# A change to a kernel

A Trainium2 kernel in raw Bass. Each change is traced through the code before it is run; then its result is given, and at the end why.

## The inputs

From the reference program:

~~~python
kernel_name = 'mk_conv_preact_d2_conv_nchw512_r2_d25f9b'
_drawn_inputs = setup_inputs
def setup_inputs(seed: int=0):
    np.random.seed(seed)
    _w = jnp.asarray
    def _rec_inputs():
        import jax
        import jax.numpy as jnp
        _gk = jax.random.key(seed)
        x = -0.0001546 + 1 * jax.random.normal(jax.random.fold_in(_gk, 1), (8, 256, 64, 64), jnp.float32)
        return x
    x = _rec_inputs()
    def _L0_conv_setup():
        import jax, jax.numpy as jnp
        import numpy as np
        WS = 8
        SHIFT = 4
        HEADS = 16
        key = jax.random.key(seed)
        k1, k2, k3 = jax.random.split(key, 3)
        x = jax.random.normal(k1, (16, 256, 64, 64), dtype=jnp.float32)
        w = jax.random.normal(k2, (HEADS, WS * WS, WS * WS), dtype=jnp.float32) * 0.02
        b = jax.random.normal(k3, (HEADS, WS * WS), dtype=jnp.float32) * 0.02
        return {'x': x, 'w': w, 'b': b}
    _L0_conv_all = _L0_conv_setup()
    _L0_conv_in = {k: v for k, v in _L0_conv_all.items() if k in ('w', 'b')}
    del _L0_conv_all
    def _L1_conv_setup():
        import jax, jax.numpy as jnp
        from jax import lax
        import numpy as np
        DIM = 8
        BN_EPS = 1e-05
        ATT_EPS = 1e-15
        key = jax.random.key(seed)
        ks = jax.random.split(key, 6)
        B, C, H, W = (2, 256, 64, 64)
        total_dim = 256
        c3 = 3 * total_dim
        x = jax.random.normal(ks[0], (B, C, H, W), dtype=jnp.float32)
        w_qkv = jax.random.normal(ks[1], (c3, C), dtype=jnp.float32) * 0.02
        w_dw = jax.random.normal(ks[2], (c3, 1, 5, 5), dtype=jnp.float32) * 0.05
        w_pw = jax.random.normal(ks[3], (c3, 8, 1, 1), dtype=jnp.float32) * 0.1
        w_proj = jax.random.normal(ks[4], (256, 2 * total_dim), dtype=jnp.float32) * 0.02
        bn_gamma = jnp.ones((256,), jnp.float32)
        bn_beta = jnp.zeros((256,), jnp.float32)
        bn_mean = jnp.zeros((256,), jnp.float32)
        bn_var = jnp.ones((256,), jnp.float32)
        return {'x': x, 'w_qkv': w_qkv, 'w_dw': w_dw, 'w_pw': w_pw, 'w_proj': w_proj, 'bn_gamma': bn_gamma, 'bn_beta': bn_beta, 'bn_mean': bn_mean, 'bn_var': bn_var}
    _L1_conv_all = _L1_conv_setup()
    _L1_conv_in = {k: v for k, v in _L1_conv_all.items() if k in ('w_qkv', 'w_dw', 'w_pw', 'w_proj', 'bn_gamma', 'bn_beta', 'bn_mean', 'bn_var')}
    del _L1_conv_all
    return {'x': x, 'L0_conv_w': _L0_conv_in['w'], 'L0_conv_b': _L0_conv_in['b'], 'L1_conv_w_qkv': _L1_conv_in['w_qkv'], 'L1_conv_w_dw': _L1_conv_in['w_dw'], 'L1_conv_w_pw': _L1_conv_in['w_pw'], 'L1_conv_w_proj': _L1_conv_in['w_proj'], 'L1_conv_bn_gamma': _L1_conv_in['bn_gamma'], 'L1_conv_bn_beta': _L1_conv_in['bn_beta'], 'L1_conv_bn_mean': _L1_conv_in['bn_mean'], 'L1_conv_bn_var': _L1_conv_in['bn_var']}
def setup_inputs(seed=0):
    import zlib
    import numpy as np
    out = dict(_drawn_inputs(seed))
    spreads = {'L1_conv_bn_gamma': (1.0, 0.6),
     'L1_conv_bn_beta': (0.0, 0.1),
     'L1_conv_bn_mean': (0.0, 0.1),
     'L1_conv_bn_var': (1.0, 0.6)}
    factors = {'L0_conv_b': 2.844,
     'L1_conv_w_qkv': 8.0,
     'L1_conv_w_dw': 8.0,
     'L1_conv_w_pw': 8.0,
     'L1_conv_w_proj': 8.0}
    for name, (base, spread) in spreads.items():
        noise = np.random.default_rng([zlib.crc32(name.encode()), seed]).standard_normal(out[name].shape)
        drawn = base * np.exp(spread * noise) if base else spread * noise
        out[name] = jnp.asarray(drawn.astype(out[name].dtype))
    for name, factor in factors.items():
        out[name] = (out[name] * factor).astype(out[name].dtype)
    return out
~~~

## The kernel

This version passes the check below. Parts that the changes do not touch are left out, as marked.

~~~python
from contextlib import ExitStack
import concourse.bass as bass
from concourse import mybir
F32 = mybir.dt.float32
F32R = mybir.dt.float32r
ALU = mybir.AluOpType
ACT = mybir.ActivationFunctionType
AX = mybir.AxisListType
P = 128
B, C, H, W = 8, 256, 64, 64
CT = C // P
GN_CH = 8
GN_EPS = 1e-5
WS, SHIFT, MIX_HEADS = 8, 4, 16
MIX_CH = C // MIX_HEADS
# ... lines 16 to 19 left out
GROUPS = WIN_ROWS // WR
GP = WR * PAIRS
FILLS = (GP + 1) // 2
D = 8
AH = 32
HT = P // D
QT = 6
NB = 16
PBK = NB + 1
PN = PBK * PBK
NPH = 16
POS = NB * NB
TAP = 8
BN_EPS = 1e-5
ATT_EPS = 1e-15
KT = 4
VW = P + 1
def at_least(eng, sem, value):
    if isinstance(value, int) and value <= 0:
        return
    eng.wait_ge(sem, value)
class Own:
    def __init__(self, eng, start):
        self.eng, self.start = eng, start
    def wait_ge(self, sem, value):
        if not isinstance(value, int):
            self.eng.wait_ge(self.start, 1)
        self.eng.wait_ge(sem, value)
# ... lines 48 to 54 left out
        self.eng, self.sem, self.base, self.n = eng, sem, 0, 0
# ... lines 56 to 61 left out
        last = dve.bn_stats(bst[:, ct, k, :], x[:, ct, 512 * k:512 * k + 512])
# ... lines 63 to 104 left out
    sem = {n: sem_of(f"{tag}_{n}") for n in ("moments", "group_sum", "var", "std", "scale", "scaled", "chain")}
    return T, sem
def make_constants(nc, ctx, two_phases, K):
    def sb(name, shape, dt=F32):
        return ctx.enter_context(nc.sbuf_tensor(name, shape, dt))
    K["ident"] = sb("ident", [P, P])
# ... lines 111 to 113 left out
    K["x_stored"] = [[ctx.enter_context(nc.semaphore(f"x_stored{i}_{g}")) for g in range(GROUPS)] for i in range(2)]
    K["taps_out"] = ctx.enter_context(nc.semaphore("taps_out"))
    K["taps_sorted"] = ctx.enter_context(nc.semaphore("taps_sorted"))
    K["pw_raw"] = sb("pw_raw", [P, QT, D])
    K["bn"] = {n: sb(f"bn_{n}", [P, CT]) for n in ("gamma", "beta", "mean", "var", "ve", "std", "r0", "t1", "t2", "t3",
# ... lines 119 to 124 stand in the diff
    K["gavg"] = two_phases.enter_context(nc.sbuf_tensor("gavg", [P, P], F32))
    K["images"] = [two_phases.enter_context(nc.sbuf_tensor(f"image{i}", [P, CT, H * W], F32)) for i in range(2)]
    K["w_qkv"] = two_phases.enter_context(nc.sbuf_tensor("wq_raw", [P, QT, C], F32))
    done = K["const_done"] = ctx.enter_context(nc.semaphore("const_done"))
# ... lines 129 to 151 left out
def window_mixing(nc, K, x_in, w_mix, b_mix, w_qkv, w_dw, x1_dram, taps_dram):
    with ExitStack() as ctx:
        def sb(name, shape, dt=F32):
            return ctx.enter_context(nc.sbuf_tensor(name, shape, dt))
        def psum(name, shape):
            return ctx.enter_context(nc.psum_tensor(name, shape, F32))
        def sem(name):
            return ctx.enter_context(nc.semaphore(name))
# ... lines 160 to 172 left out
        bias = sb("mix_bias", [P, MIX_HEADS])
# ... lines 174 to 191 left out
        x_loaded = [[sem(f"x_loaded{i}_{g}") for g in range(GROUPS)] for i in range(2)]
# ... lines 193 to 225 left out
            def load(b, i, par):
                for g in range(GROUPS):
                    y0, y1 = LOAD_ROWS[g]
                    at_least(pool, x_stored[par][g], 16 * i)
                    pool.dma_start(x[par][:, :, W * y0:W * y1],
                                   x_in[b, :, :, :].rearrange("(t p) h w -> p t (h w)", p=P)[:, :, W * y0:W * y1])\
                        .then_inc(x_loaded[par][g], 16)
# ... lines 233 to 379 left out
        def _(dve):
# ... lines 381 to 407 left out
            def add_bias(b, g, par, between={}):
                for hp in range(MIX_HEADS // 2):
# ... lines 410 to 418 left out
                    bb = bias[:, 2 * hp:2 * hp + 2].unsqueeze(2).unsqueeze(3).broadcast_to([P, 2, GP, MIX_CH])
                    dve.tensor_tensor(out, src, bb, ALU.add).then_inc(m_taken, 1)
            def add_row(b, g, par, r):
                img = x[par][:, :, :].rearrange("p t (h w) -> p t h w", w=W)
# ... lines 423 to 441 left out
            def body(i, last_body):
                for par in range(2):
# ... lines 444 to 448 left out
                    image, Tn, mvn, nsn = norm_of(b + 1)
# ... lines 450 to 453 left out
                    add_bias(b, 1, par, between)
                    add_bias(b, 2, par, {2 + 2 * r: (lambda r=r: add_row(b, 1, par, r)) for r in range(WR)})
# ... lines 456 to 462 stand in the diff
        def psum(name, shape):
            return ctx.enter_context(nc.psum_tensor(name, shape, F32))
        def sem(name):
            return ctx.enter_context(nc.semaphore(name))
        NCH = 8
        TILES = (2, 4, 3, 5, 0, 1)
        x1 = K["images"]
        xn = sb("xn", [P, 2, CT, 512])
        xh = sb("xh", [P, 2, CT, 512], F32R)
        xl = sb("xl", [P, 2, CT, 512], F32R)
        w_raw = K["w_qkv"]
        wh = sb("wqh", [P, CT, QT * P], F32R)
# ... lines 475 to 480 stand in the diff
        diag = sb("pdiag", [P, 2, P])
        bst = sb("pbst", [P, CT, 8, 6])
        mv = K["p_mv"]
        T, ns = K["p_norm"]
        o_ps = psum("o_ps", [P, 3, 512])
# ... lines 486 to 490 left out
        x_loaded = [sem(f"x1_loaded{i}") for i in range(2)]
        xn_ready, x_free = sem("pxn_ready"), sem("px_free")
        xh_ready, xl_ready = sem("xh_ready"), sem("xl_ready")
# ... lines 494 to 500 stand in the diff
        counted = sem("p_counted")
        def place(n):
            return 2 * (n // 4) + n % 2
        def image(i, par):
            if isinstance(i, int) and i == 0:
                return B - 2 + par
            return 2 * i + par - 2
        def uses(n):
            return sum(place(m) == place(n) for m in range(n))
        def inside(t, n):
            c = place(n)
            return stage[:, c, t, :, :].rearrange("p a (y x) -> p a y x", x=PBK)[:, :, c // 2:c // 2 + NB, c % 2:c % 2 + NB]
        def dense(ap):
            return ap.rearrange("p (a y x) -> p a y x", a=2, x=NB)
        block = ctx.enter_context(nc.Block())
        @block.sync
        def _(sp):
            for t in range(QT):
                rows = w_pw.rearrange("(h k o) c y x -> k h o (c y x)", k=3, o=D)[t // 2, HT * (t % 2):HT * (t % 2) + HT, :, :]
                sp.dma_start(K["pw_raw"][:, t, :], rows).then_inc(K["pw_loaded"], 16)
            with nc.allow_non_contiguous_dma(reason="256 values each"):
                for n, v in bn_in.items():
                    sp.dma_start(K["bn"][n][:, :], v.rearrange("(t p) -> p t", p=P)).then_inc(K["bn_loaded"], 16)
            sp.wait_ge(K["taps_out"], 16 * QT)
            for p in range(NPH):
                src = taps_dram.rearrange("t (h c) p n -> p c (t h) n", c=D)[p, :, :, :]
                sp.dma_start(sorted_dram[D * p:D * p + D, :, :], src).then_inc(K["taps_sorted"], 16)
            for par in range(2):
                for g in range(GROUPS):
                    sp.wait_ge(K["x_stored"][par][g], 16 * (B // 2))
            own = Own(sp, w_loaded)
            def body(i, last):
                for par in range(2):
                    b = 2 * i + par
                    for n in range(NCH):
                        c = place(n)
                        p0 = 4 * ((n // 2 + 2) % 4) + 2 * ((n + 1) % 2)
                        own.wait_ge(staged, NCH * b + n + 1)
                        for t in (2, 4, 3, 5):
                            sp.dma_start(qkv_dram[P * t:P * t + P, p0:p0 + 2, image(i, par), :], stage[:, c, t, :, :])\
                                .then_inc(stored[c], 16)
                        own.wait_ge(q_ready, NCH * b + n + 1)
                        own.wait_ge(q_ready_v, NCH * b + n + 1)
# ... lines 544 to 549 stand in the diff
        @block.gpsimd
        def _(pool):
            pool.memset(vT[:, :, :, P:VW], 1.0).then_inc(zeroed, 1)
            pool.memset(stage[:, 0:2, :, :, :], 0.0).then_inc(zeroed, 1)
            pool.wait_ge(zeroed, 3)
            def body(i, last_body):
                for par in range(2):
                    b = 2 * i + par
                    for n in range(NCH):
                        pool.wait_ge(kv_ready, 2 * (NCH * b + n + 1))
                        pool.wait_ge(kv_ready_v, 2 * (NCH * b + n + 1))
                        stage_free(pool, b, n)
                        pool.tensor_tensor(tick[:, n % 4:n % 4 + 1], K["ident"][:, 0:1], K["ident"][:, 1:2], ALU.add)
# ... lines 563 to 568 stand in the diff
            for f in range(3):
                act.wait_ge(w_turned, f + 1)
                act.activation(wh[:, :, P * 2 * f:P * 2 * f + 2 * P], t_ps[:, f % 2, :].rearrange("p (c m) -> p c m", c=CT),
                               ACT.Copy).then_inc(w_split, 1)
                act.wait_ge(w_split, 2 * f + 2)
            def split(b, n, par):
# ... lines 575 to 577 left out
                py, px = n // 2, 2 * (n % 2)
                for ct in range(CT):
                    src = x1[par][:, ct, :].rearrange("p (y py x px) -> p py px y x", py=4, x=NB, px=4)[:, py, px:px + 2, :, :]
# ... lines 581 to 584 left out
                if n == NCH - 1:
                    act.activation(T["used"][:, 0:1], T["nb"][:, 0:1], ACT.Copy).then_inc(ns["scaled"], 1)
                at_least(act, o_full, QT * (NCH * b + n - 1))
                act.activation(xh[:, n % 2, :, :], xn[:, n % 2, :, :], ACT.Copy).then_inc(xh_ready, 1)
            def body(i, last_body):
                for par in range(2):
                    b = 2 * i + par
                    split(b, 0, par)
                    for n in range(NCH):
# ... lines 594 to 596 left out
                        def key(u):
# ... lines 598 to 601 left out
                            act.activation(kv[:, n % 2, 2 * u, :], o_ps[:, (2 * u) % 3, :], ACT.Copy).then_inc(kv_ready, 1)
# ... lines 603 to 610 left out
                        act.wait_ge(o_full, o0 + 5)
                        if isinstance(b, int) and b == 0 and n == 0:
                            act.wait_ge(zeroed, 3)
                        stage_free(act, b, n)
                        act.activation(inside(0, n), dense(o_ps[:, 1, :]), ACT.Copy).then_inc(q_ready, 1)
                        turned(1)
                        if n == 6 and not (last_body and par == 1):
                            norm_std(act, b + 1, T, ns)
                    if not last_body:
                        act.wait_ge(x_free, b + 1)
                        for g in range(GROUPS):
                            act.wait_ge(K["x_stored"][par][g], 16 * (B // 2))
                        act.dma_start(x1[par][:, :, :], x1_dram[b, :, :].rearrange("(t p) n -> p t n", p=P))\
                            .then_inc(x_loaded[par], 16)
# ... lines 625 to 699 left out
        def _(dve):
# ... lines 701 to 719 left out
            def split(b, n):
                dve.wait_ge(xh_ready, NCH * b + n + 1)
                dve.tensor_tensor(xl[:, n % 2, :, :], xn[:, n % 2, :, :], xh[:, n % 2, :, :].bitcast(F32),
                                  ALU.subtract).then_inc(xl_ready, 1)
            def body(i, last_body):
                for par in range(2):
                    b = 2 * i + par
                    nxt = not (last_body and par == 1)
                    npar, ni = (1, i) if par == 0 else (0, i + 1)
                    split(b, 0)
                    for n in range(NCH):
                        if n + 1 < NCH:
                            split(b, n + 1)
                        if n == NCH - 1:
                            dve.wait_ge(xn_ready, NCH * (b + 1))
                            dve.tensor_copy(T["t1"][:, 0:1], K["ident"][:, 0:1]).then_inc(x_free, 1)
                        o0 = QT * (NCH * b + n)
                        for u in range(2):
# ... lines 738 to 743 left out
                            dve.tensor_copy(vT[:, u, :, 0:P], t_ps[:, 1, :].rearrange("p (a c) -> p a c", a=4))\
                                .then_inc(v_turned, 1)
                        dve.wait_ge(o_full, o0 + 6)
                        stage_free(dve, b, n)
                        dve.tensor_copy(inside(1, n), dense(o_ps[:, 2, :])).then_inc(q_ready_v, 1)
                        if nxt and 2 <= n < 6:
                            moments(b + 1, npar, ni, n - 2)
                        if nxt and n == 6:
                            scale(b + 1)
                    dve.wait_ge(vk_full, NCH * (b + 1))
                    at = bass.ds(image(i, par), 1)
# ... lines 755 to 766 left out
def convolved_heads(nc, K, w_proj, sorted_dram, qkv_dram, yq_dram):
    with ExitStack() as ctx:
        def sb(name, shape, dt=F32):
            return ctx.enter_context(nc.sbuf_tensor(name, shape, dt))
        def psum(name, shape):
            return ctx.enter_context(nc.psum_tensor(name, shape, F32))
        def sem(name):
            return ctx.enter_context(nc.semaphore(name))
# ... lines 775 to 777 left out
        pw_raw, bn = K["pw_raw"], K["bn"]
# ... lines 779 to 816 left out
        def load_taps(eng, half):
            eng.dma_start(taps[:, :, :].rearrange("p (k a h) n -> p k a (h n)", k=3, a=2)[:, :, half, :],
                          sorted_dram.rearrange("p (k a h) n -> p k a (h n)", k=3, a=2)[:, :, half, :])\
                .then_inc(taps_loaded[half], 16)
# ... lines 821 to 825 left out
        def _(sp):
            own = Own(sp, K["taps_sorted"])
            sp.wait_ge(K["taps_sorted"], 16 * NPH)
# ... lines 829 to 834 stand in the diff
            def body(i, last):
                for hp, h, j, s in steps_of(i):
                    if not isinstance(s, int) or s >= 2:
                        own.wait_ge(hi_ready, s - 1)
                        own.wait_ge(lo_ready, s - 1)
# ... lines 840 to 847 left out
            for c in range(2):
                sp.wait_ge(stored[c], 16 * STEPS * AH // 2)
# ... lines 850 to 997 left out
        def _(dve):
# ... lines 999 to 1011 left out
            chain(dve.tensor_tensor(bn["shift"][:, :], bn["beta"][:, :], bn["std"][:, :], ALU.subtract))
# ... lines 1013 to 1066 left out
            for n in range(AH // 4):
                dve.wait_ge(s_full, n + 1)
                dve.tensor_tensor(sums[:, 4 * n:4 * n + 4, :, :].rearrange("p h b n -> p h (b n)"),
                                  s_ps[:, n % 2, 0:4 * B * (D + 1)].rearrange("p (h n) -> p h n", h=4),
                                  heads[:, 4 * n % HT:4 * n % HT + 4].unsqueeze(2).broadcast_to([P, 4, B * (D + 1)]), ALU.mult)\
                    .then_inc(s_taken, 1)
            dve.wait_ge(s_taken, AH // 4)
# ... lines 1074 to 1080 stand in the diff
        def psum(name, shape):
            return ctx.enter_context(nc.psum_tensor(name, shape, F32))
        def sem(name):
            return ctx.enter_context(nc.semaphore(name))
        UNITS, NCH = 4, 8
        HEADS = KT * HT
        projT, spread, bn = K["projT"], K["spread"], K["bn"]
        ks = [sb(f"ks{i}", [P, KT, HEADS]) for i in range(2)]
        vkm = sb("vkm", [P, KT, P])
        vkT = sb("vkT", [P, KT, P])
# ... lines 1091 to 1102 stand in the diff
        bc_ps = psum("bc_ps", [P, 2, 2, 512])
        z_ps = psum("z_ps", [P, CT, 512])
        f_ps = psum("f_ps", [P, 512])
# ... lines 1106 to 1119 stand in the diff
        def units_of(i, last_body):
            for par in range(2):
                b = 2 * i + par
                for u in range(UNITS):
# ... lines 1124 to 1133 stand in the diff
        def _(sp):
            own = Own(sp, K["taps_out"])
            def load(b, par):
# ... lines 1137 to 1217 stand in the diff
                act.activation(parity_of(qh, n, tp), parity(n, tp), ACT.Copy).then_inc(qh_ready, 1)
# ... lines 1219 to 1225 stand in the diff
            def fold_high(b, par, half):
                act.wait_ge(f_full, 2 * b + half + 1)
# ... lines 1228 to 1268 stand in the diff
            def turn_vk(b):
                pe.wait_ge(vkm_ready, b + 1)
# ... lines 1271 to 1275 left out
            def fold(b, half):
                pe.wait_ge(vkT_ready, b + 1)
                at_least(pe, fh_ready, 2 * b + half)
                at_least(pe, fl_ready, 2 * b + half)
                for t in range(2):
                    last = pe.matmul(f_ps[:, C * t:C * t + C], vkT[:, 2 * half + t, :], projT[:, 2 * half + t, :],
                                     start=True, stop=True)
# ... lines 1283 to 1295 stand in the diff
                if tp == 0:
                    pe.wait_ge(rh_ready, g + 1)
                    pe.wait_ge(rl_ready, g + 1)
                at_least(pe, q_scaled, 4 * g + 2 * tp)
                for m, half_of in enumerate((rh, rl)):
                    for c in range(2):
                        for h in range(2):
                            rows = slice(HEADS * c + 32 * h, HEADS * c + 32 * h + 32)
                            last = pe.matmul(bc_ps[:, c, h, :], spread[rows, 2 * h + tp, :], half_of[rows, r, :],
                                             start=(m == 0), stop=(m == 1))
                last.then_inc(bc_full, 1)
# ... lines 1307 to 1315 stand in the diff
                        last = pe.matmul(z_ps[:, o, :], w[par][:, t, P * o:P * o + P], d,
                                         start=(m == 0), stop=(m == 3 * KT - 1))
                        m += 1
                last.then_inc(z_full, 1)
# ... lines 1320 to 1326 left out
            def body(i, last_body):
                for b, par, u, g, nxt in units_of(i, last_body):
                    more = nxt or u < UNITS - 1
# ... lines 1330 to 1349 stand in the diff
        def _(dve):
            heads = K["gmask"][:, :].rearrange("p (h c) -> p h c", c=D)[:, :, 0]
            for par in range(2):
                dve.memset(ks[par][:, :, :], 0.0).then_inc(zeroed, 1)
            dve.wait_ge(zeroed, 2)
            def tables(b, par):
                at = K["vk"][:, :, bass.ds(b, 1), :]
                at_least(dve, vk_turned, b)
                dve.tensor_tensor(vkm[:, :, :].rearrange("p t (a d) -> p t a d", d=D),
                                  K["gmask"][:, :].rearrange("p (a d) -> p a d", d=D).unsqueeze(1).broadcast_to([P, KT, HT, D]),
                                  at[:, :, :, 0:D].broadcast_to([P, KT, HT, D]), ALU.mult).then_inc(vkm_ready, 1)
# ... lines 1361 to 1365 left out
            def fold_low(b, par, half):
                dve.wait_ge(fh_ready, 2 * b + half + 1)
# ... lines 1368 to 1418 stand in the diff
        K = {}
        two_phases = ctx.enter_context(ExitStack())
# ... lines 1421 to 1434 stand in the diff
    import numpy as np
    import concourse.bacc as bacc
# ... lines 1437 to 1439 left out
    for name in _INS:
        arr = np.ascontiguousarray(inputs[name])
        arrays[f"in_{name}"] = arr
        aps[name] = nc.dram_tensor(f"in_{name}", arr.shape, mybir.dt.from_np(arr.dtype), kind="ExternalInput").ap()
    out = nc.dram_tensor("out_0", (B, C, H, W), F32, kind="ExternalOutput").ap()
# ... lines 1445 to 1450 stand in the diff
    }
    build(nc, aps, out, scratch)
    r = run_bass_kernel_spmd(nc, [arrays], core_ids=[0])
    return r.results[0]["out_0"]
~~~

## The check

Each version is built for the chip and then run in the instruction-level simulator with its race detector on. The run must end, and the outputs must be finite and agree with the reference within bounds. A version can fail by a data race, a semaphore race, a deadlock, NaN or inf, wrong values, a read of memory that it has not written, or a refusal by the build. The simulator fills memory that was never written with NaN and refuses most reads of bytes that still belong to an earlier tile.

## Change 1, to the kernel above

~~~diff
--- before.py
+++ after.py
@@ -119,6 +119,7 @@
                                                    "r", "inv", "mi", "shift")}
     K["pw_loaded"], K["bn_loaded"] = (ctx.enter_context(nc.semaphore(n)) for n in ("pw_loaded", "bn_loaded"))
     K["qkv_stored"] = [ctx.enter_context(nc.semaphore(f"qkv_stored{i}")) for i in range(4)]
+    K["qr_stored"] = [ctx.enter_context(nc.semaphore(f"qr_stored{i}")) for i in range(2)]
     K["wq_loaded"] = ctx.enter_context(nc.semaphore("wq_loaded"))
     K["p_mv"] = sb("pmv", [P, CT, 2])
     K["p_norm"] = norm_tiles(sb, lambda name: ctx.enter_context(nc.semaphore(name)), "p")
@@ -456,7 +457,7 @@
                     for r in range(WR):
                         add_row(b, 2, par, r)
             over_image_pairs(dve, body)
-def projections(nc, K, x1_dram, qkv_dram, w_pw, bn_in, taps_dram, sorted_dram):
+def projections(nc, K, x1_dram, qkv_dram, qr_dram, w_pw, bn_in, taps_dram, sorted_dram):
     with ExitStack() as ctx:
         def sb(name, shape, dt=F32):
             return ctx.enter_context(nc.sbuf_tensor(name, shape, dt))
@@ -475,6 +476,7 @@
         wl = sb("wql", [P, CT, QT * P], F32R)
         stage = sb("stage", [P, 4, QT, 2, PN])
         kv = sb("kv", [P, 2, 4, 512])
+        qs = sb("qs", [P, 2, 2, 512])
         kT = sb("kT", [P, 2, 4, P])
         vT = sb("vT", [P, 2, 4, VW])
         tick = sb("ptick", [P, 4])
@@ -494,7 +496,7 @@
         o_full = sem("o_full")
         kv_ready, q_ready = sem("kv_ready"), sem("q_ready")
         kv_ready_v, q_ready_v = sem("kv_ready_v"), sem("q_ready_v")
-        staged = sem("staged")
+        staged, qs_ready = sem("staged"), sem("qs_ready")
         t_full, k_turned, v_turned = sem("pt_full"), sem("k_turned"), sem("v_turned")
         vk_full, vk_taken = sem("vk_full"), sem("vk_taken")
         stored = K["qkv_stored"]
@@ -544,6 +546,10 @@
                         for t in (0, 1):
                             sp.dma_start(qkv_dram[P * t:P * t + P, p0:p0 + 2, image(i, par), :], stage[:, c, t, :, :])\
                                 .then_inc(stored[c], 16)
+                        own.wait_ge(qs_ready, NCH * b + n + 1)
+                        for t in (1, 0):
+                            sp.dma_start(qr_dram[P * t:P * t + P, 2 * n:2 * n + 2, image(i, par), :],
+                                         qs[:, n % 2, t, :].rearrange("p (a m) -> p a m", a=2)).then_inc(K["qr_stored"][n % 2], 16)
             over_image_pairs(sp, body)
         def stage_free(eng, b, n):
             at_least(eng, stored[place(n)], 16 * QT * (2 * b + uses(n)))
@@ -563,6 +569,13 @@
                         for j, t in enumerate((2, 4, 3, 5)):
                             last = pool.tensor_copy(inside(t, n), dense(kv[:, n % 2, j, :]))
                         last.then_inc(staged, 1)
+                        pool.wait_ge(q_ready, NCH * b + n + 1)
+                        pool.wait_ge(q_ready_v, NCH * b + n + 1)
+                        at_least(pool, K["qr_stored"][n % 2], 32 * (4 * b + n // 2))
+                        pool.tensor_tensor(tick[:, n % 4:n % 4 + 1], K["ident"][:, 0:1], K["ident"][:, 1:2], ALU.add)
+                        for t in range(2):
+                            last = pool.tensor_scalar(dense(qs[:, n % 2, t, :]), inside(t, n), 0.0, None, ALU.max)
+                        last.then_inc(qs_ready, 1)
             over_image_pairs(pool, body)
         @block.scalar
         def _(act):
@@ -829,6 +842,8 @@
             load_taps(sp, 0)
             for c in range(4):
                 sp.wait_ge(K["qkv_stored"][c], 16 * QT * 2 * B)
+            for c in range(2):
+                sp.wait_ge(K["qr_stored"][c], 32 * 4 * B)
             def store(h, j, s):
                 own.wait_ge(q_out, s + 1)
                 sp.dma_start(yq_v[h, :, :, 2 * POS * j:2 * POS * j + 2 * POS], qy[:, j % 2, :]).then_inc(stored[j % 2], 16)
@@ -1074,7 +1089,7 @@
             for t in range(2):
                 dve.tensor_reduce(K["vk"][:, 2 + t, :, :].rearrange("p b n -> p (b n)"),
                                   sums[:, HT * t:HT * t + HT, :, :].rearrange("p h b n -> p (b n) h"), AX.X, ALU.add)
-def output(nc, K, x1_dram, qkv_dram, yq_dram, out_dram):
+def output(nc, K, x1_dram, qr_dram, yq_dram, out_dram):
     with ExitStack() as ctx:
         def sb(name, shape, dt=F32):
             return ctx.enter_context(nc.sbuf_tensor(name, shape, dt))
@@ -1091,12 +1106,10 @@
         fh = [sb(f"fh{i}", [P, KT, C], F32R) for i in range(2)]
         fl = [sb(f"fl{i}", [P, KT, C], F32R) for i in range(2)]
         x1 = [sb(f"ox{i}", [P, CT, H * W]) for i in range(2)]
-        q_in = sb("q_in", [P, 4, 2, 2 * PN])
-        q = sb("q", [P, 4 + NCH, 2, 512])
+        q = sb("q", [P, NCH, KT, 512])
         qh = sb("qh", [P, 2, KT, 512], F32R)
         ql = sb("ql", [P, 2, KT, 512], F32R)
-        zs = sb("zs", [P, CT, 512])
-        rec = sb("orec", [P, 512])
+        zs = sb("zs", [P, 512])
         rh = sb("rh", [P, 2, 512], F32R)
         rl = sb("rl", [P, 2, 512], F32R)
         den_ps = psum("oden_ps", [P, 512])
@@ -1106,14 +1119,13 @@
         zeroed = sem("ks_zeroed")
         x_loaded = [sem(f"ox_loaded{i}") for i in range(2)]
         x_stored = [sem(f"ox_stored{i}") for i in range(2)]
-        q_loaded = [sem(f"q_loaded{i}") for i in range(4)]
-        y_loaded = [sem(f"y_loaded{i}") for i in range(NCH)]
-        q_relu = sem("q_relu")
+        q_loaded = [sem(f"q_loaded{i}") for i in range(NCH)]
         den_full, den_taken, rec_ready, rh_ready, rl_ready = (sem(n) for n in
                                                               ("den_full", "den_taken", "rec_ready", "rh_ready", "rl_ready"))
         bc_full, q_scaled = sem("bc_full"), sem("q_scaled")
-        qh_ready, ql_pool, ql_dve = sem("qh_ready"), sem("ql_pool"), sem("ql_dve")
-        z_full, z_taken, added = sem("z_full"), sem("z_taken"), sem("z_added")
+        qh_ready, ql_ready = sem("qh_ready"), sem("ql_ready")
+        z_full, z_taken = sem("z_full"), sem("z_taken")
+        added, added_late = sem("z_added"), sem("z_added_late")
         vkm_ready, vk_turned, vkT_ready = sem("vkm_ready"), sem("vk_turned"), sem("vkT_ready")
         f_full, fh_ready, fl_ready, ks_ready = sem("f_full"), sem("fh_ready"), sem("fl_ready"), sem("ks_ready")
         block = ctx.enter_context(nc.Block())
@@ -1124,10 +1136,8 @@
                     yield b, par, u, UNITS * b + u, not (last_body and par == 1)
         def unit_ahead(b, par, u, d):
             return (b, par, u + d) if u + d < UNITS else (b + 1, 1 - par, u + d - UNITS)
-        def queries(n, t):
-            return q[:, n % 4 if t < 2 else 4 + n, t % 2, :]
         def parity(n, tp):
-            return q[:, n % 4:5 + n:4 + n - n % 4, tp, :]
+            return q[:, n, tp:KT:2, :]
         def parity_of(part, n, tp):
             return part[:, n % 2, tp:KT:2, :]
         @block.sync
@@ -1137,81 +1147,62 @@
                 sp.dma_start(x1[par][:, :, :], x1_dram[b, :, :].rearrange("(t p) n -> p t n", p=P))\
                     .then_inc(x_loaded[par], 16)
             def load_q(b, n):
-                p0 = 4 * ((n // 2 + 2) % 4) + 2 * ((n + 1) % 2)
-                for t in (1, 0):
-                    sp.dma_start(q_in[:, n % 4, t, :], qkv_dram[P * t:P * t + P, p0:p0 + 2, b, :])\
-                        .then_inc(q_loaded[n % 4], 16)
-            def load_y(b, n):
                 for t in range(2):
-                    sp.dma_start(q[:, 4 + n, t, :], yq_dram[P * t:P * t + P, 2 * n:2 * n + 2, b, :])\
-                        .then_inc(y_loaded[n], 16)
+                    sp.dma_start(q[:, n, 2 + t, :], yq_dram[P * t:P * t + P, 2 * n:2 * n + 2, b, :]).then_inc(q_loaded[n], 16)
+                    sp.dma_start(q[:, n, t, :], qr_dram[P * t:P * t + P, 2 * n:2 * n + 2, b, :]).then_inc(q_loaded[n], 16)
             for n in range(4):
                 load_q(0, n)
-                load_y(0, n)
+            load(0, 0)
             for n in range(4, NCH):
-                sp.wait_ge(q_relu, n - 3)
                 load_q(0, n)
-            for n in range(4, NCH):
-                load_y(0, n)
-            load(0, 0)
             def body(i, last_body):
                 for b, par, u, g, nxt in units_of(i, last_body):
                     if nxt:
                         for c in range(2):
-                            relu_before, lows_before = 2 * g + c + 5, 2 * g + c + 1
-                            own.wait_ge(q_relu, relu_before)
+                            lows_before = 4 * g + 2 * c + 2
+                            own.wait_ge(ql_ready, lows_before)
                             load_q(b + 1, 2 * u + c)
-                            own.wait_ge(ql_dve, lows_before)
-                            own.wait_ge(ql_pool, lows_before)
-                            load_y(b + 1, 2 * u + c)
-                    if u == 2 and nxt:
+                    if u == 1 and nxt:
                         if not isinstance(b, int) or b > 0:
                             own.wait_ge(x_stored[1 - par], 16 * (i + par))
                         load(b + 1, 1 - par)
                     if u == UNITS - 1:
-                        own.wait_ge(added, 2 * NCH * (b + 1))
+                        own.wait_ge(added, NCH * (b + 1))
+                        own.wait_ge(added_late, NCH * (b + 1))
                         sp.dma_start(out_dram[b, :, :].rearrange("(t p) n -> p t n", p=P), x1[par][:, :, :])\
                             .then_inc(x_stored[par], 16)
             over_image_pairs(sp, body)
             for par in range(2):
                 sp.wait_ge(x_stored[par], 16 * (B // 2))
+        def placed(par, o, n):
+            py, px = n // 2, 2 * (n % 2)
+            return x1[par][:, o, :].rearrange("p (y py x px) -> p py px y x", py=4, x=NB, px=4)[:, py, px:px + 2, :, :]
+        def dense(ap):
+            return ap.rearrange("p (a y x) -> p a y x", a=2, x=NB)
         @block.gpsimd
         def _(pool):
             def low(k, n):
-                pool.wait_ge(qh_ready, 2 * k + 2)
-                pool.tensor_tensor(parity_of(ql, n, 1), parity(n, 1), parity_of(qh, n, 1).bitcast(F32), ALU.subtract)\
-                    .then_inc(ql_pool, 1)
-            def add(k, n, par, o):
-                pool.wait_ge(z_taken, 2 * k + o + 1)
-                py, px = n // 2, 2 * (n % 2)
-                img = x1[par][:, o, :].rearrange("p (y py x px) -> p py px y x", py=4, x=NB, px=4)[:, py, px:px + 2, :, :]
-                pool.tensor_tensor(img, zs[:, o, :].rearrange("p (a y x) -> p a y x", a=2, x=NB), img,
-                                   ALU.add).then_inc(added, 1)
+                for tp in range(2):
+                    pool.wait_ge(qh_ready, 2 * k + tp + 1)
+                    pool.tensor_tensor(parity_of(ql, n, tp), parity(n, tp), parity_of(qh, n, tp).bitcast(F32), ALU.subtract)\
+                        .then_inc(ql_ready, 1)
+            def add(k, n, par):
+                pool.wait_ge(z_taken, k + 1)
+                img = placed(par, 1, n)
+                pool.tensor_tensor(img, dense(zs[:, :]), img, ALU.add).then_inc(added_late, 1)
             low(0, 0)
             def body(i, last_body):
                 for b, par, u, g, nxt in units_of(i, last_body):
                     low(2 * g + 1, 2 * u + 1)
                     if u == 0:
                         pool.wait_ge(x_loaded[par], 16 * (i + 1))
-                    add(2 * g, 2 * u, par, 0)
-                    add(2 * g, 2 * u, par, 1)
+                    add(2 * g, 2 * u, par)
                     if nxt or u < UNITS - 1:
                         low(2 * g + 2, (2 * u + 2) % NCH)
-                    add(2 * g + 1, 2 * u + 1, par, 0)
-                    add(2 * g + 1, 2 * u + 1, par, 1)
+                    add(2 * g + 1, 2 * u + 1, par)
             over_image_pairs(pool, body)
         @block.scalar
         def _(act):
-            def relu(b, n):
-                row, c = n // 4, n % 2
-                act.wait_ge(q_loaded[n % 4], 32 * (2 * b + n // 4 + 1))
-                at_least(act, ql_dve, NCH * b + n - 3)
-                at_least(act, ql_pool, NCH * b + n - 3)
-                for t in range(2):
-                    src = q_in[:, n % 4, t, :].rearrange("p (a y x) -> p a y x", a=2, x=PBK)
-                    last = act.activation(queries(n, t).rearrange("p (a y x) -> p a y x", a=2, x=NB),
-                                          src[:, :, row:row + NB, c:c + NB], ACT.Relu)
-                last.then_inc(q_relu, 1)
             def high(g, c, n, tp):
                 act.wait_ge(q_scaled, 4 * g + 2 * tp + c + 1)
                 at_least(act, z_full, 2 * (2 * g + c - 1))
@@ -1219,7 +1210,7 @@
             def rec_high(g, r):
                 act.wait_ge(rec_ready, 2 * g + 2)
                 at_least(act, bc_full, 2 * (g - 1))
-                act.activation(rh[:, r, :], rec[:, :], ACT.Copy).then_inc(rh_ready, 1)
+                act.activation(rh[:, r, :], den_ps[:, :], ACT.Copy).then_inc(rh_ready, 1)
             def vk_out(b):
                 act.wait_ge(vk_turned, b + 1)
                 act.activation(vkT[:, :, :].rearrange("p t c -> p (t c)"), f_ps[:, :], ACT.Copy).then_inc(vkT_ready, 1)
@@ -1228,41 +1219,34 @@
                 at_least(act, z_full, 2 * NCH * (b - 1))
                 act.activation(fh[par][:, 2 * half:2 * half + 2, :].rearrange("p t c -> p (t c)"), f_ps[:, :], ACT.Copy)\
                     .then_inc(fh_ready, 1)
-            def take(k, o):
-                act.wait_ge(z_full, 2 * k + o + 1)
-                at_least(act, added, 2 * k - 1 + o)
-                act.activation(zs[:, o, :], z_ps[:, o, :], ACT.Identity, bias=bn["shift"][:, o:o + 1]).then_inc(z_taken, 1)
+            def take(k):
+                act.wait_ge(z_full, 2 * k + 2)
+                at_least(act, added_late, k)
+                act.activation(zs[:, :], z_ps[:, 1, :], ACT.Identity, bias=bn["shift"][:, 1:2]).then_inc(z_taken, 1)
             vk_out(0)
             fold_high(0, 0, 0)
             fold_high(0, 0, 1)
-            for n in range(4):
-                relu(0, n)
             rec_high(0, 0)
             high(0, 0, 0, 0)
             high(0, 0, 0, 1)
-            relu(0, 4)
+            rec_high(1, 1)
             def body(i, last_body):
                 for b, par, u, g, nxt in units_of(i, last_body):
                     more = nxt or u < UNITS - 1
                     high(g, 1, 2 * u + 1, 0)
-                    if more:
-                        rec_high(g + 1, (u + 1) % 2)
                     high(g, 1, 2 * u + 1, 1)
-                    take(2 * g, 0)
-                    if nxt or u < UNITS - 2:
-                        relu(b if u < 2 else b + 1, (2 * u + 5) % NCH)
-                    take(2 * g, 1)
+                    take(2 * g)
                     if more:
                         high(g + 1, 0, (2 * u + 2) % NCH, 0)
+                    if nxt or u < UNITS - 2:
+                        rec_high(g + 2, u % 2)
+                    if more:
                         high(g + 1, 0, (2 * u + 2) % NCH, 1)
                     if nxt and u == 1:
                         vk_out(b + 1)
                     if nxt and u >= 2:
                         fold_high(b + 1, 1 - par, u - 2)
-                    take(2 * g + 1, 0)
-                    if nxt or u < UNITS - 3:
-                        relu(b if u < 1 else b + 1, (2 * u + 6) % NCH)
-                    take(2 * g + 1, 1)
+                    take(2 * g + 1)
             over_image_pairs(act, body)
         @block.tensor
         def _(pe):
@@ -1283,13 +1267,12 @@
                 last.then_inc(f_full, 1)
             def denominators(b, par, u, g):
                 pe.wait_ge(ks_ready, b + 1)
-                at_least(pe, den_taken, 2 * g)
-                pe.wait_ge(q_relu, 2 * g + 2)
+                at_least(pe, rl_ready, g)
                 for c in range(2):
-                    pe.wait_ge(y_loaded[2 * u + c], 32 * (b + 1))
+                    pe.wait_ge(q_loaded[2 * u + c], 64 * (b + 1))
                 for t in range(KT):
                     for c in range(2):
-                        last = pe.matmul(den_ps[HEADS * c:HEADS * c + HEADS, :], ks[par][:, t, :], queries(2 * u + c, t),
+                        last = pe.matmul(den_ps[HEADS * c:HEADS * c + HEADS, :], ks[par][:, t, :], q[:, 2 * u + c, t, :],
                                          start=(t == 0), stop=(t == KT - 1))
                 last.then_inc(den_full, 1)
             def to_channels(g, r, tp):
@@ -1307,9 +1290,10 @@
             def project(k, n, par, o):
                 if o == 0:
                     pe.wait_ge(qh_ready, 2 * k + 2)
-                    pe.wait_ge(ql_pool, k + 1)
-                    pe.wait_ge(ql_dve, k + 1)
-                at_least(pe, z_taken, 2 * k - 1 + o)
+                    pe.wait_ge(ql_ready, 2 * k + 2)
+                    at_least(pe, added, k)
+                else:
+                    at_least(pe, z_taken, k)
                 m = 0
                 for t in range(KT):
                     for w, d in ((fh, qh[:, n % 2, t, :]), (fl, qh[:, n % 2, t, :]), (fh, ql[:, n % 2, t, :])):
@@ -1330,20 +1314,20 @@
                     if u == 0:
                         pe.wait_ge(fh_ready, 2 * (b + 1))
                         pe.wait_ge(fl_ready, 2 * (b + 1))
-                    project(2 * g, 2 * u, par, 0)
+                    if nxt or u < UNITS - 2:
+                        bb, pp, uu = unit_ahead(b, par, u, 2)
+                        denominators(bb, pp, uu, g + 2)
                     if more:
                         to_channels(g + 1, (u + 1) % 2, 0)
+                    project(2 * g, 2 * u, par, 0)
                     project(2 * g, 2 * u, par, 1)
                     if more:
                         to_channels(g + 1, (u + 1) % 2, 1)
-                    project(2 * g + 1, 2 * u + 1, par, 0)
-                    if nxt or u < UNITS - 2:
-                        bb, pp, uu = unit_ahead(b, par, u, 2)
-                        denominators(bb, pp, uu, g + 2)
                     if nxt and u == 1:
                         turn_vk(b + 1)
                     if nxt and u >= 2:
                         fold(b + 1, u - 2)
+                    project(2 * g + 1, 2 * u + 1, par, 0)
                     project(2 * g + 1, 2 * u + 1, par, 1)
             over_image_pairs(pe, body)
         @block.vector
@@ -1368,51 +1352,58 @@
                 dve.tensor_tensor(fl[par][:, 2 * half:2 * half + 2, :].rearrange("p t c -> p (t c)"), f_ps[:, :],
                                   fh[par][:, 2 * half:2 * half + 2, :].rearrange("p t c -> p (t c)").bitcast(F32),
                                   ALU.subtract).then_inc(fl_ready, 1)
-            def reciprocals(g):
-                dve.wait_ge(den_full, g + 1)
-                at_least(dve, rh_ready, g)
-                for half in range(2):
-                    n = slice(256 * half, 256 * half + 256)
-                    dve.tensor_scalar(rec[:, n], den_ps[:, n], ATT_EPS, None, ALU.add).then_inc(den_taken, 1)
-                    dve.wait_ge(den_taken, 2 * g + half + 1)
-                    dve.reciprocal(rec[:, n], rec[:, n]).then_inc(rec_ready, 1)
+            def reciprocals(g, half):
+                if half == 0:
+                    dve.wait_ge(den_full, g + 1)
+                n = slice(256 * half, 256 * half + 256)
+                dve.tensor_scalar(den_ps[:, n], den_ps[:, n], ATT_EPS, None, ALU.add).then_inc(den_taken, 1)
+                dve.wait_ge(den_taken, 2 * g + half + 1)
+                dve.reciprocal(den_ps[:, n], den_ps[:, n]).then_inc(rec_ready, 1)
             def rec_low(g, r):
                 dve.wait_ge(rh_ready, g + 1)
-                dve.tensor_tensor(rl[:, r, :], rec[:, :], rh[:, r, :].bitcast(F32), ALU.subtract).then_inc(rl_ready, 1)
+                dve.tensor_tensor(rl[:, r, :], den_ps[:, :], rh[:, r, :].bitcast(F32), ALU.subtract).then_inc(rl_ready, 1)
             def scale(g, u, tp):
                 dve.wait_ge(bc_full, 2 * g + tp + 1)
                 for c in range(2):
                     at = parity(2 * u + c, tp)
                     dve.tensor_tensor(at, at, bc_ps[:, c, :, :], ALU.mult).then_inc(q_scaled, 1)
-            def low(k, n):
-                dve.wait_ge(qh_ready, 2 * k + 1)
-                dve.tensor_tensor(parity_of(ql, n, 0), parity(n, 0), parity_of(qh, n, 0).bitcast(F32), ALU.subtract)\
-                    .then_inc(ql_dve, 1)
+            def add(k, n, par):
+                dve.wait_ge(z_full, 2 * k + 1)
+                img = placed(par, 0, n)
+                dve.scalar_tensor_tensor(img, dense(z_ps[:, 0, :]), bn["shift"][:, 0:1], img, ALU.add, ALU.add).then_inc(added, 1)
             tables(0, 0)
             fold_low(0, 0, 0)
             fold_low(0, 0, 1)
-            reciprocals(0)
+            reciprocals(0, 0)
+            reciprocals(0, 1)
             rec_low(0, 0)
             scale(0, 0, 0)
             scale(0, 0, 1)
-            low(0, 0)
-            reciprocals(1)
+            reciprocals(1, 0)
+            reciprocals(1, 1)
+            rec_low(1, 1)
             def body(i, last_body):
                 for b, par, u, g, nxt in units_of(i, last_body):
                     more = nxt or u < UNITS - 1
-                    low(2 * g + 1, 2 * u + 1)
+                    ahead = nxt or u < UNITS - 2
+                    if ahead:
+                        reciprocals(g + 2, 0)
                     if more:
-                        rec_low(g + 1, (u + 1) % 2)
                         scale(g + 1, (u + 1) % UNITS, 0)
+                    if u == 0:
+                        dve.wait_ge(x_loaded[par], 16 * (i + 1))
+                    add(2 * g, 2 * u, par)
                     if nxt and u == 0:
                         tables(b + 1, 1 - par)
+                    if ahead:
+                        reciprocals(g + 2, 1)
                     if more:
                         scale(g + 1, (u + 1) % UNITS, 1)
-                        low(2 * g + 2, (2 * u + 2) % NCH)
+                    if ahead:
+                        rec_low(g + 2, u % 2)
                     if nxt and u >= 2:
                         fold_low(b + 1, 1 - par, u - 2)
-                    if nxt or u < UNITS - 2:
-                        reciprocals(g + 2)
+                    add(2 * g + 1, 2 * u + 1, par)
             over_image_pairs(dve, body)
 def build(nc, a, out, scratch):
     with ExitStack() as ctx:
@@ -1421,14 +1412,14 @@
         make_constants(nc, ctx, two_phases, K)
         window_mixing(nc, K, a["x"], a["L0_conv_w"], a["L0_conv_b"], a["L1_conv_w_qkv"], a["L1_conv_w_dw"],
                       scratch["x1"], scratch["taps"])
-        projections(nc, K, scratch["x1"], scratch["qkv"], a["L1_conv_w_pw"],
+        projections(nc, K, scratch["x1"], scratch["qkv"], scratch["qr"], a["L1_conv_w_pw"],
                     {"gamma": a["L1_conv_bn_gamma"], "beta": a["L1_conv_bn_beta"], "mean": a["L1_conv_bn_mean"],
                      "var": a["L1_conv_bn_var"]}, scratch["taps"], scratch["taps_sorted"])
         two_phases.close()
         K["projT"] = ctx.enter_context(nc.sbuf_tensor("projT", [P, KT, C], F32))
         K["spread"] = ctx.enter_context(nc.sbuf_tensor("spread", [P, KT, P], F32R))
         convolved_heads(nc, K, a["L1_conv_w_proj"], scratch["taps_sorted"], scratch["qkv"], scratch["yq"])
-        output(nc, K, scratch["x1"], scratch["qkv"], scratch["yq"], out.rearrange("b c h w -> b c (h w)"))
+        output(nc, K, scratch["x1"], scratch["qr"], scratch["yq"], out.rearrange("b c h w -> b c (h w)"))
 _INS = ["x", "L0_conv_w", "L0_conv_b", "L1_conv_w_qkv", "L1_conv_w_dw", "L1_conv_w_pw", "L1_conv_w_proj",
         "L1_conv_bn_gamma", "L1_conv_bn_beta", "L1_conv_bn_mean", "L1_conv_bn_var"]
 def kernel(**inputs):
@@ -1445,6 +1436,7 @@
     scratch = {
         "x1": nc.dram_tensor("x1_scratch", (B, C, H * W), F32, kind="Internal").ap(),
         "qkv": nc.dram_tensor("qkv_scratch", (3 * C, NPH, B, PN), F32, kind="Internal").ap(),
+        "qr": nc.dram_tensor("qr_scratch", (2 * P, NPH, B, POS), F32, kind="Internal").ap(),
         "yq": nc.dram_tensor("yq_scratch", (C, NPH, B, POS), F32, kind="Internal").ap(),
         "taps_sorted": nc.dram_tensor("tap_sorted", (P, QT * HT, TAP * TAP), F32, kind="Internal").ap(),
         "taps": nc.dram_tensor("tap_scratch", (QT, P, NPH, TAP * TAP), F32, kind="Internal").ap(),
~~~

### Trace

1. The diff in order.
 - Constants: new semaphores `qr_stored0/1`.
 - `projections`: new argument `qr_dram`, SBUF `qs` [P,2,2,512] (8192 bytes per partition), semaphore `qs_ready`. SP gains two stores per n from `qs`. Pool gains a ReLU from `stage` tiles 0 and 1 into `qs`.
 - `convolved_heads`: SP also waits for `qr_stored`.
 - `output`: `q_in` and `rec` go, `q` becomes [P,8,4,512], `zs` shrinks to [P,512], and `ql_ready`, `added`, `added_late` and `q_loaded` are rearranged. ReLU leaves Act, reciprocals work in place in `den_ps`, and DVE adds half 0 from PSUM.
 - PE, Act, DVE and Pool orders change.
 - `build` and `kernel`: scratch `qr` of shape (256,16,B,256).

2. Space in `projections`. The large tiles are stage 55488, images 65536, w_qkv 6144, gavg 512, xn/xh/xl 24576, wh/wl 12288, kv 16384, qs 8192, kT 4096, vT 4128 and pdiag 1024, together 198368 bytes. Usable space is about 212992, which leaves over 14 KB for constants that are a few KB where printed. In `output`, `q` grows by 64K − 48K = 16K, while q_in (18496), rec (2048) and half of zs (2048) go, so the sum falls.

3. `qs` counts. The slot is n%2. For n=0, b=0 Pool waits for nothing. For n=2 it waits for 32, the two stores of n=0. For n=7, b=7 it waits for 32*(28+3)=992, and 31 earlier uses of slot 1 give exactly 992. The end wait 32*4*8=1024 equals 32 uses times 32. SP reads `qs` after `qs_ready` reaches 8b+n+1. The `qr` rows 2n and 2n+1 are stored for each image and are read in `output` only after the final waits.

4. Can SP and Pool block each other here? SP at n waits for `qs_ready`. Pool raises it after `q_ready`, `q_ready_v` and earlier `qr` stores. None needs a later SP store, so no cycle forms.

5. Who may overwrite what the new Pool instruction reads? It reads `inside(t, n)`, with t = 0 written by Act and t = 1 by DVE. `place(n)=2*(n//4)+n%2` gives 0,1,0,1,2,3,2,3. Thus `inside(0,0)` and `inside(0,2)` are the same bytes: both use c=0 with offsets 0,0. Act writes n=2 after `act.wait_ge(o_full, o0 + 5)` and `stage_free(act, b, n)`. The latter is `stored[0] >= 16*6*(0+1)=96`.

6. Does 96 imply that Pool finished its ReLU for n=0? SP issues the six stage stores after `staged`, `q_ready` and `q_ready_v` reach 1. Only after issuing them does it execute `own.wait_ge(qs_ready, ...)`. All six can land with `qs_ready` at 0. Pool raises `staged` on the last of the four key/value copies, before the new ReLU. Therefore neither `stored[0]`=96 nor `staged`=1 covers the read. DVE meets the same case at `dve.tensor_copy(inside(1,n), ...)`, again guarded by `stage_free` and `o_full`.

7. Is there an indirect wait? Act and DVE must refill `kv[:, n % 2]` at n=2, and one previous reader is Pool's copy for n=0. That reuse needs `staged` of 1, raised before the ReLU. The exact wait stands in omitted lines. Only `staged` of 2 would cover it, since Pool reaches copy(1) after ReLU(0), and a two-slot `kv` does not require that. `qs_ready` has one printed waiter, SP. PE's printed role supplies `o_full` and never waits for `qs_ready`. No printed line closes this read against the overwrite.

8. Other trips. n=3 against n=1 uses place 1 with the same gap, and n=6 against n=4, n=7 against n=5 repeat it. Across images, n=0 of b=1 reuses place 0, last used at n=2. The `kv` reuse there requires `staged` of 7, thus copy(6), which follows ReLU(5) on Pool; n=2 is covered. The exposed distance is two chunks within an image.

9. The second `tick` write uses the same column n%4 as the first in that n. Both are writes by the same Pool lanes, with copies between. The Trainium skill's GPSIMD page orders each core's own work and warns about cores reading others' partitions; here partitions match. This is weaker than step 6.

10. `output` q buffer. `load_q(b+1, 2u+c)` waits for `ql_ready >= 4g+2c+2`, which is both parities of k=2g+c. Low follows high, scale and denominators, so every reader is finished. Four transfers of 16 give 64 per image, matching `64 * (b + 1)`. The x load at u=1 waits for 16*(i+par), the stores of that slot so far.

11. `den_ps`. `denominators(g+2)` waits for `rl_ready` g+2, so rec_low(g+1) and Act's read before it are done. For g=0 the prologue supplies two rec_lows. The in-place add waits for `den_taken` before reciprocal; Act waits for `rec_ready` 2g+2. No two engines share the bank at once. `rh` slot u%2 is rewritten only after `bc_full` 2(g+1), both broadcasts of unit g.

12. Cycle test at middle g. PE: den(g+2), channels(g+1,0), project(2g,0), project(2g,1), channels(g+1,1), project(2g+1). DVE: reciprocals half 0, scale 0, add(2g), half 1, scale 1, rec_low, add(2g+1). Act's `rec_high(g+2)` follows `take(2g)` and high parity 0; its inputs come earlier on DVE. Pool's low(2g+2) needs high parity 1, which precedes take(2g+1). Every dependence points forward. In the last image `ahead` and `more` are dropped consistently.

13. DVE add: one PSUM tensor (`z_ps[:,0]`), a [P,1] SBUF scalar and `img` in SBUF. The PSUM page allows at most one PSUM tensor input. `img` needs three free dims; whether this opcode's layout holds three is not stated. Project half 0 waits for `added`, half 1 for `z_taken`, and they use separate banks.

14. Weighing. The counts, buffers and orders of `output` hold. The new read of `stage` by Pool has no release to Act and DVE: their reuse gate counts only DMA stores, and those may finish first. The forecast is an unordered read and write of `stage` at n=0 against n=2, with the operand layout of step 13 and the omitted `kv` wait as the remaining uncertainty.

Verdict before the run: it fails with a data race (chance of passing: 25 in 100).

### Result

The version was refused by the build.

~~~text
AssertionError: scalar_tensor_tensor: in1 lowers to [[8192, 128], [1, 2], [256, 16], [4, 16]], which has 3 free dimensions of more than one element; the compiler back end takes at most two besides the partition dimension (contiguous dimensions merge: slice or rearrange the operand so that they do, or issue one scalar_tensor_tensor per outer index) (the compiler back end: "ScalarTensorTensor instruction requires 2D or 3D inputs")
  line 1407, in _: over_image_pairs(dve, body)
  line 49, in over_image_pairs: body(0, False)
  line 1395, in body: add(2 * g, 2 * u, par)
  line 1373, in add: dve.scalar_tensor_tensor(img, dense(z_ps[:, 0, :]), bn["shift"][:, 0:1], img, ALU.add, ALU.add).then_inc(added, 1)
~~~

## Trying a fix

The message refuses `in1` of the new DVE `add`, left open by step 13. `placed` keeps px, y and x apart: `[1, 2]`, `[256, 16]` and `[4, 16]` do not merge, giving three free dimensions where `scalar_tensor_tensor` takes two. `out` is the same `img`. The change set this off by moving half 0 from Pool's `tensor_tensor` to this instruction. One instruction per px leaves y and x, as the message suggests; `added` must still rise once per chunk. No other printed line issues this opcode.

The same patch closes steps 5 to 7. Act and DVE overwrite `inside(t, 2)` on `stored[0]` of 96, which Pool's ReLU of n=0 does not precede. `stage_free`, common to every writer, is the place to wait for `qs_ready`.

~~~diff
--- before.py
+++ after.py
@@ -554,4 +554,5 @@
         def stage_free(eng, b, n):
             at_least(eng, stored[place(n)], 16 * QT * (2 * b + uses(n)))
+            at_least(eng, qs_ready, NCH * b + n - 1)
         @block.gpsimd
         def _(pool):
@@ -1371,5 +1372,9 @@
                 dve.wait_ge(z_full, 2 * k + 1)
                 img = placed(par, 0, n)
-                dve.scalar_tensor_tensor(img, dense(z_ps[:, 0, :]), bn["shift"][:, 0:1], img, ALU.add, ALU.add).then_inc(added, 1)
+                z = dense(z_ps[:, 0, :])
+                for a in range(2):
+                    last = dve.scalar_tensor_tensor(img[:, a, :, :], z[:, a, :, :], bn["shift"][:, 0:1], img[:, a, :, :],
+                                                    ALU.add, ALU.add)
+                last.then_inc(added, 1)
             tables(0, 0)
             fold_low(0, 0, 0)
~~~

Each instruction now has at most two free dimensions, and `added` still counts eight per image. The wait for 8b+n-1 covers the ReLU of n-2, the nearest earlier user of a place; that ReLU needs only earlier chunks, so no cycle forms. Left over are the second `tick` write and a possible reuse of the bytes of `qs` by `convolved_heads`, whose layout is left out and whose end wait comes after `load_taps(sp, 0)`. A pass is more likely than not. Chance of passing: 66 in 100.

The patched version failed with a data race.

~~~text
RaceCondition: Single-core race (core 0)
WRITE(ptick) without proper synchronization with prior op WRITE(ptick) which is Pool instruction #405, but this WRITE is only synchronized with Pool instructions through #404.
Prior Instruction I-5985 :  PL TensorTensor wait:S[kv_ready_v]>=2 out=[dt.float32@ptick_set:[[4, 128], [1, 1]]] in=[dt.float32@ident_set:[[128, 128], [1, 1]], dt.float32@ident_set+1:[[128, 128], [1, 1]]] op=AluOpType.add 
Current Instruction I-5992 :  PL TensorTensor wait:S[q_ready_v]>=1 out=[dt.float32@ptick_set:[[4, 128], [1, 1]]] in=[dt.float32@ident_set:[[128, 128], [1, 1]], dt.float32@ident_set+1:[[128, 128], [1, 1]]] op=AluOpType.add 
~~~

### A second try, on top of the first

The first fault is gone: the build accepts the split `add`. The run now shows the second `tick` write, which step 9 passed as weaker. I-5985 and I-5992 both write column `n % 4` of `ptick` at n=0. The later one waits for `q_ready_v` of 1, from a DVE write that needs nothing Pool did after #404, so #405 is not covered. Four columns separate one write per chunk; the change added another to the same column. A repair gives the second write its own four columns. Four chunks later, `qr_stored` covers that write through `qs_ready` and the stores. Whether a reuse without a wait also threatens `qs` at the phase's end depends on a layout that is left out: `convolved_heads` waits for `qr_stored` only after `load_taps(sp, 0)`, so as a precaution SP waits in `projections` too.

~~~diff
--- before.py
+++ after.py
@@ -480,5 +480,5 @@
         kT = sb("kT", [P, 2, 4, P])
         vT = sb("vT", [P, 2, 4, VW])
-        tick = sb("ptick", [P, 4])
+        tick = sb("ptick", [P, 8])
         diag = sb("pdiag", [P, 2, P])
         bst = sb("pbst", [P, CT, 8, 6])
@@ -552,4 +552,6 @@
                                          qs[:, n % 2, t, :].rearrange("p (a m) -> p a m", a=2)).then_inc(K["qr_stored"][n % 2], 16)
             over_image_pairs(sp, body)
+            for c in range(2):
+                sp.wait_ge(K["qr_stored"][c], 32 * 4 * B)
         def stage_free(eng, b, n):
             at_least(eng, stored[place(n)], 16 * QT * (2 * b + uses(n)))
@@ -574,5 +576,5 @@
                         pool.wait_ge(q_ready_v, NCH * b + n + 1)
                         at_least(pool, K["qr_stored"][n % 2], 32 * (4 * b + n // 2))
-                        pool.tensor_tensor(tick[:, n % 4:n % 4 + 1], K["ident"][:, 0:1], K["ident"][:, 1:2], ALU.add)
+                        pool.tensor_tensor(tick[:, 4 + n % 4:5 + n % 4], K["ident"][:, 0:1], K["ident"][:, 1:2], ALU.add)
                         for t in range(2):
                             last = pool.tensor_scalar(dense(qs[:, n % 2, t, :]), inside(t, n), 0.0, None, ALU.max)
~~~

The two writes of a chunk now touch different bytes, and each column returns only four chunks later, behind waits that cover its last write. The added end wait counts 32 uses of 32, or 1024, which the stores reach. `ptick` grows by 16 bytes per partition. Remaining risks are the two unsynchronized halves of the DVE `add`, which interleave but share no element, and orders in `output` that rest on omitted lines. A pass is likelier than not. Chance of passing: 72 in 100.

The patched version passed the check.

The run confirms that the patched version builds and passes, though not on a chip. It cures the refusal. The `stage` guard was not tested alone; SP's end wait guesses at left-out layout. "the nearest earlier user of a place" fails at n=0, 1, 4 and 5, where `qs_ready` orders more than needed. "common to every writer" omits `pool.memset(stage[:, 0:2, :, :, :], 0.0)`, ordered by `zeroed`.

## Why change 1 failed

The rule that decides the refusal comes from the message: this instruction takes at most two free dimensions. Before the change `pool.tensor_tensor` took the same image view, with the shift already applied on Act.

The second rule, also from the check: two Pool writes to the same bytes need a wait that covers the first, or an explicit drain between them. Formerly each column was written once in four chunks. Both writes store the same sum, and no printed line reads it, so the wider `ptick` only quiets the check.

On a chip. The build refuses this version, so no program exists and nothing reaches a chip.

The trace in hindsight. Step 13 reached the place and counted "three free dims", then left the question as "not stated". Step 14 ranked a race above it, although a build refusal comes before any run. The printed hint was the change of opcode: the image view moved from `tensor_tensor` to `scalar_tensor_tensor`, so its acceptance by the old opcode carried nothing over.

Step 9 took the same Pool lanes as enough order for two writes of one column. The check asks for a wait there, and the first try left the line alone.

Step 6 says that all six stage stores follow `q_ready` and `q_ready_v`. Only the last two do; the first four need `staged` alone. The conclusion about `qs_ready` stands.

The race of steps 5 to 8 is a separate matter: it follows from the printed lines, but the `kv` wait is left out, and no run showed it. In the patched version `stage_free` waits for `qs_ready` of 1 at n=2 of the first image, which covers the ReLU of n=0.

To carry over. When an operation moves to `scalar_tensor_tensor`, write out the lowered step and count pairs of every operand, `out` too, merge what merges, and check that no more than two free dimensions of more than one element remain.
